# A change to a kernel

A Trainium2 kernel in raw Bass. Each change is traced through the code before it is run; then its result is given, and at the end why.

## The inputs

From the reference program:

~~~python
kernel_name = 'mk_xattn_seq_d2_seqx_r4_f9a3ee'
~~~

The reference program's inputs, by name, type and shape:

~~~text
x: float32 [128, 128, 256]
ctx_1024: float32 [128, 128, 256]
mask_1x1xSxS2_fk1: float32 [1, 1, 128, 128]
mask_Bx1x1xS2_fk0: float32 [128, 1, 1, 128]
L0_xattn_mask: float32 [256, 256]
L0_xattn_wq: float32 [128, 16, 3]
L0_xattn_wk: float32 [128, 16, 3]
L0_xattn_wv: float32 [128, 16, 3]
L0_xattn_gamma: float32 [128]
L0_xattn_beta: float32 [128]
L1_xattn_mha1_wq: float32 [256, 256]
L1_xattn_mha1_bq: float32 [256]
L1_xattn_mha1_wk: float32 [256, 256]
L1_xattn_mha1_bk: float32 [256]
L1_xattn_mha1_wv: float32 [256, 256]
L1_xattn_mha1_bv: float32 [256]
L1_xattn_mha1_wo: float32 [256, 256]
L1_xattn_mha1_bo: float32 [256]
L1_xattn_mha2_wq: float32 [256, 256]
L1_xattn_mha2_bq: float32 [256]
L1_xattn_mha2_wk: float32 [256, 256]
L1_xattn_mha2_bk: float32 [256]
L1_xattn_mha2_wv: float32 [256, 256]
L1_xattn_mha2_bv: float32 [256]
L1_xattn_mha2_wo: float32 [256, 256]
L1_xattn_mha2_bo: float32 [256]
L1_xattn_ffn_w1: float32 [256, 1024]
L1_xattn_ffn_b1: float32 [1024]
L1_xattn_ffn_w2: float32 [1024, 256]
L1_xattn_ffn_b2: float32 [256]
L1_xattn_ln1_g: float32 [256]
L1_xattn_ln1_b: float32 [256]
L1_xattn_ln2_g: float32 [256]
L1_xattn_ln2_b: float32 [256]
L1_xattn_ln3_g: float32 [256]
L1_xattn_ln3_b: float32 [256]
~~~

## The kernel

This version passes the check below. Parts that the changes do not touch are left out, as marked.

~~~python
from contextlib import ExitStack
import concourse.bass as bass
from concourse import mybir
F32 = mybir.dt.float32
BF16 = mybir.dt.bfloat16
ALU = mybir.AluOpType
ACT = mybir.ActivationFunctionType
P = 128
D = 16
TILES = 4
TOK = TILES * P
CHUNKS = 16
HI, MID, LO = range(3)
SLOTS = [(HI, HI), (HI, MID), (HI, LO), (MID, HI), (MID, MID), (LO, HI)]
STACK = len(SLOTS) * D
STACKED = STACK + 3
# ... lines 17 to 23 stand in the diff
        self.u = 2 * k + par
    def plus(self, n):
        at = self.par + n
        return Unit(self.k + at // 2, at % 2)
    def number(self):
        return self.u if isinstance(self.u, int) else None
def wait_sp(sp, sem, value, passed):
    if isinstance(value, int):
        wait(sp, sem, value)
    else:
        wait_apart(sp, sem, value, passed)
def wait(eng, sem, value):
    if isinstance(value, int) and value <= 0:
        return
    eng.wait_ge(sem, value)
def wait_apart(eng, sem, value, passed):
    eng.wait_ge(sem, value).then_inc(passed, 1)
def iterations(eng, n, before, after, body):
    assert n % 2 == 0
    first = 1
    last = max(n // 2 - (before + 1) // 2, first)
    for t in range(-before, 2 * first):
        body(Unit(t // 2, t % 2))
    if last > first:
        with eng.Fori(first, last) as k:
            body(Unit(k, 0))
# ... lines 50 to 55 stand in the diff
def reset(nc, sems):
    with nc.Block() as block:
        @block.gpsimd
        def _(pool):
            for s in sems:
                pool.sem_clear(s)
def constants(nc, top, l0, io, c):
    def sb(name, shape, dt=F32):
        c[name] = top.enter_context(nc.sbuf_tensor(name, shape, dt))
        return c[name]
# ... lines 66 to 68 left out
    L = io["x"].shape[2]
    LT = L // P
    NB = io["x"].shape[0]
    F = io["ffn_w1"].shape[1]
    ident = sb("ident", [P, P])
    identb = sb("identb", [P, P], BF16)
# ... lines 75 to 86 left out
    conv = {n: sb_l0(f"conv_{n}", [P, 3, P]) for n in "qkv"}
# ... lines 88 to 92 left out
    with ExitStack() as ctx:
        dense = {n: ctx.enter_context(nc.sbuf_tensor(f"dense_{n}", [P, 3, P], F32)) for n in "qk"}
        pad = ctx.enter_context(nc.sbuf_tensor("pad_rows", [P, P], F32))
        wo = {m: ctx.enter_context(nc.sbuf_tensor(f"setup_wo_{m}", [P, 2, L], F32)) for m in ("mha1", "mha2")}
# ... lines 97 to 103 left out
        turned = top.enter_context(nc.semaphore("masks_turned"))
# ... lines 105 to 179 left out
def attention(nc, top, c, io, phase):
    conv = phase == 0
    name = ("l0", "mha1", "mha2")[phase]
    H = 8 if conv else 16
    QUADS = H // 4
    KT = 2 if conv else 1
    BU = TILES // KT
# ... lines 187 to 200 stand in the diff
        sems = []
        def sem(n):
            sems.append(ctx.enter_context(nc.semaphore(f"{name}_{n}")))
            return sems[-1]
        if conv:
            x_pad = sb("x_pad", [P, 2, BU, L + 2])
            c_pad = sb("c_pad", [P, 2, BU, L + 2])
        else:
            xin = sb("xin", [P, 2, 2, TOK])
        if phase == 2:
            craw = sb("craw", [P, 2, TILES, L])
            cin = sb("cin", [P, 2, 2, TOK])
            pmask = sb("pmask", [P, 2, TILES, P])
        if not conv:
            wq, wk, wv, wo = (sb(n, [P, 2, L]) for n in ("wq", "wk", "wv", "wo"))
# ... lines 216 to 228 stand in the diff
        merged = sb("merged", [P, H * D])
        merged_t = sb("merged_t", [P, 2, P])
# ... lines 231 to 236 left out
        bank = [ctx.enter_context(nc.psum_tensor(f"{name}_bank{i}", [P, 512], F32)) for i in range(8)]
        work, sbank, tbank, pvbank, fbank = bank[0:2], bank[2:4], bank[4:6], bank[6], bank[7]
        const_ready, ones_ready = sem("const_ready"), sem("ones_ready")
        passed = {e: sem(f"passed_{e}") for e in ("pe", "act", "dve", "pool", "sp")}
        weights = sem("weights")
        xin_ld = [sem(f"xin_ld{i}") for i in range(2)]
        resid_ld = [sem(f"resid_ld{i}") for i in range(2)]
        pmask_ld = [sem(f"pmask_ld{i}") for i in range(2)]
# ... lines 245 to 259 stand in the diff
        turn_mm, recip_done, merged_done = sem("turn_mm"), sem("recip_done"), sem("merged_done")
        mt_mm, mt_out = sem("mt_mm"), sem("mt_out")
        out_mm = sem("out_mm")
# ... lines 263 to 269 stand in the diff
            c_units = io["ctx"].rearrange("(u b) c l -> u c b l", b=BU)
            out_rows = io["x1"].rearrange("(u b) s d -> u s b d", b=BU)
            out_cols = io["x1t"].rearrange("(u b) k p s -> u p (b k) s", b=BU)
# ... lines 273 to 275 left out
        else:
            src_t, src, dst, dst_t = (("x1t", "x1", "o1", "o1t"), ("o1t", "o1", "o2", "o2t"))[phase - 1]
# ... lines 278 to 280 left out
            out_rows = io[dst].rearrange("(u b) s d -> u s b d", b=BU)
            out_cols = io[dst_t].rearrange("(u b) k p s -> u p k b s", b=BU)
            bo = c[f"{name}_bo"]
# ... lines 284 to 313 stand in the diff
        block = running.enter_context(nc.Block())
        @block.sync
        def _(sp):
            if not conv:
# ... lines 318 to 325 stand in the diff
                else:
                    for kt in range(2):
                        sp.dma_start(xin[:, u.par, kt, :].rearrange("p (b s) -> p b s", b=BU),
                                     xt_units[u.u][:, kt]).then_inc(xin_ld[u.par], 16)
# ... lines 330 to 335 left out
            def load_resid(u):
                if conv:
                    wait_sp(sp, turn_mm, TILES * (u.u - 1), passed["sp"])
                else:
                    wait_sp(sp, z_done, TILES * (u.u - 1), passed["sp"])
                sp.dma_start(resid[:, u.par, :].rearrange("p (b d) -> p b d", b=BU),
# ... lines 342 to 359 stand in the diff
                else:
                    for kt in range(2):
                        sp.dma_start(out_cols[u.u][:, kt],
# ... lines 363 to 379 left out
        @block.tensor
        def _(pe):
# ... lines 382 to 487 stand in the diff
                for s in range(4):
                    mm = nc.tensor.matmul(pvbank[32 * s:32 * s + 32, q * P:(q + 1) * P],
                                          vals[:, u.par, (j // KT) * KT + kt, 4 * q + s, :],
                                          probs[:, i % 4, s * P:(s + 1) * P], start=(kt == 0), stop=(kt == KT - 1),
                                          tile_position=(0, 32 * s))
                mm.then_inc(att_pv, 1)
# ... lines 494 to 500 stand in the diff
                    mm = nc.tensor.transpose(fbank[:, q * P:(q + 1) * P], heads_out[:, j % 2, q * P:(q + 1) * P],
                                             c["ident"][:, :])
                if conv:
                    mm = nc.tensor.transpose(fbank[:, 2 * P:3 * P], resid[:, u.par, j * P:(j + 1) * P], c["ident"][:, :])
                mm.then_inc(turn_mm, 1)
            def turn_merged(u, j):
                pe.wait_ge(merged_done, TILES * u.u + j + 1)
                for a in range(2):
                    mm = nc.tensor.transpose(fbank[:, a * P:(a + 1) * P], merged[:, a * P:(a + 1) * P], c["ident"][:, :])
                mm.then_inc(mt_mm, 1)
            def output_step(u, j):
                pe.wait_ge(mt_out, TILES * u.u + j + 1)
# ... lines 513 to 550 stand in the diff
                        pv_step(t, i)
# ... lines 552 to 589 stand in the diff
                    wait_apart(act, att_mm, CHUNKS * u.u + i + 1, passed["act"])
                else:
                    act.wait_ge(att_masked, CHUNKS * u.u + i + 1)
                if phase == 2:
                    b = TILES * u.u + ATT[i][0]
                    ins = nc.scalar.activation(probs[:, i % 4, :], tbank[i % 2][:, :], ACT.Exp,
                                               bias=c["pad_bias"][:, bass.ds(b, 1)])
                else:
                    ins = nc.scalar.activation(probs[:, i % 4, :], tbank[i % 2][:, :], ACT.Exp)
                ins.then_inc(att_exp, 1)
# ... lines 600 to 638 stand in the diff
        @block.vector
        def _(dve):
            nc.vector.memset(vals[:, :, :, :, D:32], 0.0).then_inc(max_step, 1)
            dve.wait_ge(max_step, 1)
            nc.vector.memset(vals[:, :, :, :, D:D + 1], 1.0).then_inc(const_ready, 1)
# ... lines 644 to 647 left out
            def max_of(u, i):
                j, h0 = SCO[i]
                if phase == 2 and i == 0:
                    dve.wait_ge(pmask_ready, u.u + 1)
                wait(dve, score_max, CHUNKS * u.u + i - 1)
                wait_apart(dve, score_mm, CHUNKS * u.u + i + 1, passed["dve"])
# ... lines 654 to 676 stand in the diff
                if conv:
                    l0 = (j % 2) * P
                    mask = c["mask0t"][:, kt, l0:l0 + P]
                else:
                    mask = c["mask1t"][:, :]
                bank_ = tbank[i % 2][:, :].rearrange("p (s l) -> p s l", s=4)
                nc.vector.tensor_tensor(bank_, bank_, mask.unsqueeze(1).to_broadcast([P, 4, P]), ALU.add
                                        ).then_inc(att_masked, 1)
            def merge(u, j):
                n = TILES * u.u + j
                heads = fbank[:, 0:QUADS * P].rearrange("p (h e) -> p h e", e=32)
                dve.wait_ge(turn_mm, n + 1)
                nc.vector.reciprocal(recips[:, :].unsqueeze(2), heads[:, :, D:D + 1]).then_inc(recip_done, 1)
                dve.wait_ge(recip_done, n + 1)
                nc.vector.tensor_tensor(merged[:, :].rearrange("p (h d) -> p h d", d=D), heads[:, :, 0:D],
                                        recips[:, :].unsqueeze(2).to_broadcast([P, H, D]), ALU.mult
                                        ).then_inc(merged_done, 1)
# ... lines 694 to 700 stand in the diff
                    ins = nc.vector.tensor_tensor(z[:, r, :], fbank[:, 2 * P:3 * P], merged[:, :], ALU.add)
# ... lines 702 to 713 left out
            def normalise(u, j):
                n = TILES * u.u + j
                r = j % 2
                dve.wait_ge(rstd_done, n + 1)
                nc.vector.tensor_scalar(z[:, r, :], z[:, r, :], moments[:, r, 0:1], rstd[:, r, 0:1],
# ... lines 719 to 743 stand in the diff
            def pad_edges(u):
                wait_apart(pool, xin_ld[u.par], 16 * XIN_LOADS * (u.k + 1), passed["pool"])
                for buf in (x_pad, c_pad):
                    ins = nc.gpsimd.tensor_copy(buf[:, u.par, :, 0:L + 2:L + 1], buf[:, u.par, :, 2:L:L - 3])
                ins.then_inc(padded, 1)
# ... lines 749 to 753 left out
            def scale_pmask(u):
                wait_apart(pool, pmask_ld[u.par], 16 * (u.k + 1), passed["pool"])
                m = pmask[:, u.par, :, :]
# ... lines 757 to 763 stand in the diff
                n = HALVES * u.u + i
                rest = yproj[:, i % 2, :]
                pool.wait_ge(mid_done, n + 1)
                nc.gpsimd.tensor_tensor(parts[:, u.par, i, LO, :], rest, parts[:, u.par, i, MID, :], ALU.subtract
                                        ).then_inc(split_done, 1)
            def power(u, j):
                n = TILES * u.u + j
                r = j % 2
                pool.wait_ge(var_done, n + 1)
                nc.gpsimd.tensor_tensor(rstd[:, r, :], moments[:, r, 1:2], c["minus_half"][:, :], ALU.pow
                                        ).then_inc(rstd_done, 1)
            def affine(u, j):
# ... lines 776 to 780 left out
                nc.gpsimd.tensor_tensor(row, z[:, j % 2, :], ln_g[:, 0:W], ALU.mult).then_inc(scaled, 1)
                pool.wait_ge(scaled, n + 1)
                nc.gpsimd.tensor_tensor(row, row, ln_b[:, 0:W], ALU.add).then_inc(y_done, 1)
            def body(t):
# ... lines 785 to 804 stand in the diff
        reset(nc, sems)
def feed_forward(nc, top, c, io):
    NB, _, L = io["x"].shape
    F = io["ffn_w1"].shape[1]
    FT = F // P
    N = NB // TILES
    EPS = 1e-6
    with ExitStack() as ctx:
        def sb(n, shape, dt=F32):
            return ctx.enter_context(nc.sbuf_tensor(f"ffn_{n}", shape, dt))
        def sem(n):
            return ctx.enter_context(nc.semaphore(f"ffn_{n}"))
        w1, w2 = sb("w1", [P, 2, F]), sb("w2", [P, FT, L])
        xin = sb("xin", [P, 2, 2, TOK])
# ... lines 819 to 823 left out
        hbank = [ctx.enter_context(nc.psum_tensor(f"ffn_h{i}", [P, 512], F32)) for i in range(4)]
        obank = [ctx.enter_context(nc.psum_tensor(f"ffn_o{i}", [P, 512], F32)) for i in range(4)]
        weights = sem("weights")
        xin_ld = [sem(f"xin_ld{i}") for i in range(2)]
# ... lines 828 to 831 left out
        z_done, stats_done, moments_done, var_done, rstd_done = (
            sem("z_done"), sem("stats_done"), sem("moments_done"), sem("var_done"), sem("rstd_done"))
        normed, scaled, y_done = sem("normed"), sem("scaled"), sem("y_done")
        passed, passed_sp = sem("passed_dve"), sem("passed_sp")
# ... lines 836 to 971 left out
    NB, S, L = arrays["in_x"].shape
# ... lines 973 to 979 left out
~~~

## The check

Each version is built for the chip and then run in the instruction-level simulator with its race detector on. The run must end, and the outputs must be finite and agree with the reference within bounds. A version can fail by a data race, a semaphore race, a deadlock, NaN or inf, wrong values, a read of memory that it has not written, or a refusal by the build. The simulator fills memory that was never written with NaN and refuses most reads of bytes that still belong to an earlier tile. The race detector takes semaphore waits and drains, with what follows from them, as order. Queue order serves between TensorE's matmuls and transposes, except in the row-tile case below; on another engine it does not order a compute instruction's write after an earlier compute instruction's read, whatever the distance. It also counts as data races, when nothing orders them, two engines on one PSUM bank and 32-partition quadrant, reads included; two matmuls from different row tiles of one tiling mode into one bank and quadrant; and two Pool instructions in which different Q7 cores both read or both write the same 16 partitions, the cores being counted from each operand's start partition. A wait on an engine's compute instruction covers its earlier compute instructions. Most reads of SBUF or PSUM bytes last written under another tensor's name are refused, padding included.

## Change 1, to the kernel above

~~~diff
--- before.py
+++ after.py
@@ -17,7 +17,23 @@
 MASKED = -1.0e9
 LOWEST = -3.0e38
 PV_LAG = 2
-F_AT = (7, 8, 9, 11, 8, 10)
+FINISH = ({"turn": 6, "merge": 7, "norm": 7, "normalise": 9},
+          {"turn": 6, "merge": 7, "turn_merged": 7, "output": 8, "norm": 9, "normalise": 11})
+SCORE_SLOTS = ([5 + i * 13 // 15 for i in range(CHUNKS)], [6 + i * 12 // 15 for i in range(CHUNKS)],
+               [6 + i * 12 // 15 for i in range(CHUNKS)])
+WORK = (
+    [((0,), "values", 1, 0), ((1,), "values", 1, 1), ((2,), "turn_y", -1, 2), ((4,), "max", 0, 1),
+     ((6,), "turn_y", -1, 3), ((7, 8), "project", 2, 0), ((9, 10), "project", 2, 1), ((10,), "turn_y", 0, 0),
+     ((13,), "max", 1, 0), ((14,), "turn_y", 0, 1)],
+    [((0,), "values", 1, 0), ((2,), "values", 1, 1), ((4,), "turn_y", -1, 2), ((4,), "max", 0, 1),
+     ((5,), "project", 2, 0), ((7,), "project", 2, 1), ((8,), "turn_y", -1, 3),
+     ((9,), "project", 2, 2), ((11,), "project", 2, 3), ((12,), "turn_y", 0, 0), ((14,), "max", 1, 0),
+     ((15,), "turn_y", 0, 1)],
+    [((0,), "values", 1, 0), ((2,), "values", 1, 1), ((3,), "context", 2, 0), ((4,), "turn_y", -1, 2),
+     ((4,), "max", 0, 1), ((5,), "project", 2, 0), ((6,), "context", 2, 1), ((7,), "project", 2, 1),
+     ((8,), "turn_y", -1, 3), ((9,), "project", 2, 2), ((11,), "project", 2, 3), ((12,), "turn_y", 0, 0),
+     ((14,), "max", 1, 0), ((15,), "turn_y", 0, 1)],
+)
 class Unit:
     def __init__(self, k, par):
         self.k, self.par = k, par
@@ -50,6 +66,35 @@
             body(Unit(k, 1))
     for t in range(2 * last, n + after):
         body(Unit(t // 2, t % 2))
+class WorkBanks:
+    def __init__(self, uses, n):
+        self.uses, self.n = uses, n
+        self.at = {(what, step): (i, off) for i, (_, what, off, step) in enumerate(uses)}
+        assert len(uses) % 2 == 0
+    def bank(self, what, step):
+        return self.at[what, step][0] % 2
+    def before(self, t, place):
+        if t.number() is None:
+            return len(self.uses) * t.u + place + self.before(Unit(1, 0), 0) - 2 * len(self.uses)
+        return sum(0 <= i + off < self.n for i in range(-3, t.u + 1)
+                   for p, (_, _, off, _) in enumerate(self.uses) if i < t.u or p < place)
+    def number(self, u, what, step):
+        place, off = self.at[what, step]
+        return self.before(u.plus(-off), place)
+    def free(self, u, what, step):
+        place, off = self.at[what, step]
+        t, place = u.plus(-off), place - 2
+        while t.number() is None or t.number() >= -3:
+            if place < 0:
+                t, place = t.plus(-1), place + len(self.uses)
+            elif exists(t.plus(self.uses[place][2]), self.n):
+                return self.before(t, place) + 1
+            else:
+                place -= 2
+        return 0
+    def in_slot(self, t, slot):
+        return [(t.plus(off), what, step, slots.index(slot), len(slots))
+                for slots, what, off, step in self.uses if slot in slots and exists(t.plus(off), self.n)]
 def exists(unit, n):
     at = unit.number()
     return at is None or 0 <= at < n
@@ -187,14 +232,13 @@
     N = io["x"].shape[0] // BU
     GROUPS = H // 8
     HALVES = 2 * GROUPS
-    VSTEPS = 1 if conv else 2
+    VSTEPS = 2
     W = P if conv else 2 * P
     SCALE = 8.0 ** -0.5 if conv else float(D) ** -0.5
     EPS = 1e-5 if conv else 1e-6
     L = io["x"].shape[2]
     KEYS = KT * P
     SH = 512 // KEYS
-    TT = P // 1
     with ExitStack() as ctx:
         def sb(n, shape, dt=F32):
             return ctx.enter_context(nc.sbuf_tensor(f"{name}_{n}", shape, dt))
@@ -216,13 +260,13 @@
         resid = sb("resid", [P, 2, TILES * W])
         yproj = sb("yproj", [P, 2, TOK])
         parts = sb("parts", [P, 2, HALVES, 3, TOK], BF16)
-        stack = sb("stack", [P, 2, 2, H, TOK], BF16)
+        stack = sb("stack", [P, 2, 2 * H, TOK], BF16)
         vals = sb("vals", [P, 2, TILES, H, 32])
         junk = sb("junk", [P, 2, 512], BF16)
         maxes = sb("maxes", [P, TILES, H])
         max_rest = sb("max_rest", [P, TILES, H])
         max_parts = sb("max_parts", [P, TILES, 3, H], BF16)
-        max_rows = sb("max_rows", [3 * H, TOK], BF16)
+        max_rows = sb("max_rows", [3 * H, 2 * P], BF16)
         probs = sb("probs", [P, 4, 512])
         heads_out = sb("heads_out", [P, 2, QUADS * P])
         recips = sb("recips", [P, H])
@@ -245,15 +289,12 @@
         padded = sem("padded")
         pmask_ready = sem("pmask_ready")
         resid_ready = sem("resid_ready")
-        ctx_mm, ctx_out = sem("ctx_mm"), sem("ctx_out")
-        proj_mm, proj_out = sem("proj_mm"), sem("proj_out")
+        work_mm, work_out = sem("work_mm"), sem("work_out")
         mid_done = sem("mid_done")
         rest_step, split_done = sem("rest_step"), sem("split_done")
-        val_mm, val_out = sem("val_mm"), sem("val_out")
-        stack_in = [[sem(f"stack_in{p}{g}") for g in range(GROUPS)] for p in range(2)]
+        stack_in = [sem(f"stack_in{p}") for p in range(2)]
         score_mm, score_max = sem("score_mm"), sem("score_max")
         max_step, max_split = sem("max_step"), sem("max_split")
-        max_mm, max_out = sem("max_mm"), sem("max_out")
         max_in = [sem(f"max_in{i}") for i in range(2)]
         att_mm, att_masked, att_exp, att_pv = sem("att_mm"), sem("att_masked"), sem("att_exp"), sem("att_pv")
         heads_done = sem("heads_done")
@@ -263,7 +304,6 @@
         z_done, stats_done, moments_done, var_done, rstd_done = (
             sem("z_done"), sem("stats_done"), sem("moments_done"), sem("var_done"), sem("rstd_done"))
         normed, scaled, y_done = sem("normed"), sem("scaled"), sem("y_done")
-        yt_mm, yt_out = sem("yt_mm"), sem("yt_out")
         stored = [sem(f"stored{i}") for i in range(2)]
         if conv:
             x_units = io["x"].rearrange("(u b) c l -> u c b l", b=BU)
@@ -284,30 +324,38 @@
             ln_g, ln_b, ln_gc, ln_bc = (c[f"ln{phase}_{n}"] for n in ("g", "b", "gc", "bc"))
         mask2_units = io["mask2"].rearrange("(u b) i j m -> u (b i j m)", b=TILES) if phase == 2 else None
         XIN_LOADS = 2 if conv else (2 if phase == 1 else 3)
-        HALF_SIDE = [(g, side) for g in range(GROUPS) for side in range(2)]
+        HALF_SIDE = [(g, side) for side in range(2) for g in range(GROUPS)]
+        FILLS = [(s, pair[0], (0, 1)) for s, pair in enumerate(SLOTS) if conv and pair[0] == pair[1]]
+        FILLS += [(s, pair[side], (side,)) for s, pair in enumerate(SLOTS) for side in range(2)
+                  if not (conv and pair[0] == pair[1])]
+        def place(side, h):
+            return 2 * h + side if conv else H * side + 2 * (h % 8) + h // 8
+        def side_of(sides):
+            if len(sides) == 2:
+                return slice(0, 2 * H)
+            return slice(sides[0], 2 * H, 2) if conv else slice(H * sides[0], H * sides[0] + H)
         def att_chunks():
             return [(j, q, kt) for j in range(TILES) for q in range(QUADS) for kt in range(KT)]
-        def score_chunks():
-            return [(j, h) for g in range(GROUPS) for j in range(TILES) for h in range(8 * g, 8 * g + 8, SH)]
-        ATT, SCO = att_chunks(), score_chunks()
+        ATT = att_chunks()
+        SCO = [(j, h) for j in range(TILES) for h in range(0, H, SH)]
         assert len(ATT) == len(SCO) == CHUNKS
-        SCORE_SLOT = [5 + i // 2 for i in range(CHUNKS)]
-        MAX_SLOT = 14
-        NORM_STEP = 4 if conv else 5
-        V_SLOT = range(VSTEPS)
-        C_SLOT = [2, 3]
-        P_SLOT = [4, 5, 7, 9] if not conv else [2, 4]
-        def finish_at(slot, step):
-            for off in (0, -1):
-                for j in range(TILES):
-                    if 4 * j + F_AT[step] == slot - 16 * off:
-                        return off, j
-            return None
-        def all_finish(n, t, slot, step):
-            at = finish_at(slot, step)
-            if at and exists(t.plus(at[0]), n):
-                return t.plus(at[0]), at[1]
-            return None
+        SCORE_SLOT, finish = SCORE_SLOTS[phase], FINISH[not conv]
+        banks = WorkBanks(WORK[phase], N)
+        P_SLOT = [slots[-1] for slots, what, _, _ in WORK[phase] if what == "project"]
+        def scores_in(t, slot):
+            return [(t.plus(off), i) for off in (0, 1) for i in range(CHUNKS)
+                    if SCORE_SLOT[i] == slot + 16 * (1 - off) and exists(t.plus(off), N)]
+        def splits_in(t, slot):
+            return [(t.plus(off), half) for off in (0, 1) for half in range(2)
+                    if SCORE_SLOT[8 * half + 7] + 1 == slot + 16 * (1 - off) and exists(t.plus(off), N)]
+        def finish_in(t, slot, step):
+            return [(t.plus(off), j) for off in (0, -1) for j in range(TILES)
+                    if 4 * j + finish[step] == slot - 16 * off and exists(t.plus(off), N)]
+        def work_count(u, what, step):
+            return banks.number(u, what, step) + 1
+        def turned(u, j, back=0):
+            v, i = u.plus((j - back) // TILES), (j - back) % TILES
+            return work_count(v, "turn_y", i) if exists(v, N) else 0
         def projected(u, i):
             return HALVES * u.u + i + 1
         running = ExitStack()
@@ -318,8 +366,8 @@
                 for t, n in ((wq, "wq"), (wk, "wk"), (wv, "wv"), (wo, "wo")):
                     sp.dma_start(t[:, :, :], io[f"{name}_{n}"].rearrange("(k p) n -> p k n", p=P)).then_inc(weights, 16)
             def load(u):
-                wait_sp(sp, proj_mm, projected(u.plus(-2), HALVES - 1), passed["sp"])
-                wait_sp(sp, val_mm, VSTEPS * (u.u - 1), passed["sp"])
+                if exists(u.plus(-2), N):
+                    wait_sp(sp, work_mm, work_count(u.plus(-2), "values", VSTEPS - 1), passed["sp"])
                 if conv:
                     sp.dma_start(x_pad[:, u.par, :, 1:L + 1], x_units[u.u]).then_inc(xin_ld[u.par], 16)
                     sp.dma_start(c_pad[:, u.par, :, 1:L + 1], c_units[u.u]).then_inc(xin_ld[u.par], 16)
@@ -342,18 +390,18 @@
                              res_units[u.u]).then_inc(resid_ld[u.par], 16)
             def fill_stack(u):
                 wait_sp(sp, att_mm, CHUNKS * (u.u - 1), passed["sp"])
-                for i, (g, side) in enumerate(HALF_SIDE):
-                    wait_sp(sp, split_done, projected(u, i), passed["sp"])
-                    for s, pair in enumerate(SLOTS):
-                        sp.dma_start(stack[s * D:(s + 1) * D, u.par, side, 8 * g:8 * g + 8, :],
-                                     parts[:, u.par, i, pair[side], :]).then_inc(stack_in[u.par][g], 16)
+                wait_sp(sp, split_done, projected(u, HALVES - 1), passed["sp"])
+                for s, part, sides in FILLS:
+                    sp.dma_start(stack[s * D:(s + 1) * D, u.par, side_of(sides), :],
+                                 parts[:, u.par, GROUPS * sides[0]:GROUPS * (sides[-1] + 1), part, :]
+                                 ).then_inc(stack_in[u.par], 16)
             def store(u):
                 wait_sp(sp, y_done, TILES * (u.u + 1), passed["sp"])
                 if conv:
                     sp.dma_start(out_cols[u.u], y[:, u.par, :, :]).then_inc(stored[u.par], 16)
                 else:
                     sp.dma_start(out_rows[u.u], y[:, u.par, :, :]).then_inc(stored[u.par], 16)
-                wait_sp(sp, yt_out, TILES * (u.u + 1), passed["sp"])
+                wait_sp(sp, work_out, turned(u, TILES - 1), passed["sp"])
                 if conv:
                     sp.dma_start(out_rows[u.u], y_t[:, u.par, :].rearrange("p (b d) -> p b d", b=BU)
                                  ).then_inc(stored[u.par], 16)
@@ -382,106 +430,86 @@
             if not conv:
                 pe.wait_ge(weights, 16 * 4)
             pe.wait_ge(const_ready, 1)
-            def context_step(u, i):
+            def context_step(u, i, bank_):
                 if i == 0:
                     pe.wait_ge(xin_ld[u.par], 16 * XIN_LOADS * (u.k + 1))
-                wait(pe, val_out, VSTEPS * (u.u - 1) + i + 1 if not isinstance(u.u, int) or u.u >= 1 else 0)
                 for j in range(TILES):
-                    mm = nc.tensor.transpose(work[i][:, j * P:(j + 1) * P], craw[:, u.par, j, i * P:(i + 1) * P],
+                    mm = nc.tensor.transpose(bank_[:, j * P:(j + 1) * P], craw[:, u.par, j, i * P:(i + 1) * P],
                                              c["ident"][:, :])
-                mm.then_inc(ctx_mm, 1)
-            def project_step(u, i):
+                mm.then_inc(work_mm, 1)
+            def project_step(u, i, bank_, piece, pieces):
                 g, side = HALF_SIDE[i]
-                if i == 0:
+                if piece == 0:
+                    if i == 0 and conv:
+                        pe.wait_ge(padded, u.u + 1)
+                    elif i == 0 and phase == 1:
+                        pe.wait_ge(xin_ld[u.par], 16 * XIN_LOADS * (u.k + 1))
+                    elif side == 1 and g == 0 and phase == 2:
+                        pe.wait_ge(work_out, work_count(u, "context", 1))
+                taps = 3 if conv else 2
+                for tap in range(taps * piece // pieces, taps * (piece + 1) // pieces):
                     if conv:
-                        pe.wait_ge(padded, u.u + 1)
-                    elif phase == 1:
-                        pe.wait_ge(xin_ld[u.par], 16 * XIN_LOADS * (u.k + 1))
-                if i >= 2:
-                    pe.wait_ge(proj_out, projected(u, i - 2))
-                elif phase == 2:
-                    pe.wait_ge(ctx_out, 2 * u.u + i + 1)
-                    if i == 0:
-                        pe.wait_ge(ctx_out, 2 * u.u + 2)
-                elif phase == 1:
-                    wait(pe, val_out, VSTEPS * (u.u - 1) + i + 1 if u.number() != 0 else 0)
-                elif i == 0:
-                    wait(pe, val_out, u.u)
-                else:
-                    wait(pe, max_out, u.u - 1)
-                if conv:
-                    src = (x_pad, c_pad)[side]
-                    for tap in range(3):
-                        mm = nc.tensor.matmul(work[i % 2][:, :].rearrange("p (b l) -> p b l", b=BU),
-                                              c["conv"]["qk"[side]][:, tap, :], src[:, u.par, :, tap:tap + L],
-                                              start=(tap == 0), stop=(tap == 2))
-                else:
-                    w = (wq, wk)[side]
-                    src = cin if phase == 2 and side == 1 else xin
-                    for kt in range(2):
-                        mm = nc.tensor.matmul(work[i % 2][:, :], w[:, kt, g * P:(g + 1) * P], src[:, u.par, kt, :],
-                                              start=(kt == 0), stop=(kt == 1))
-                mm.then_inc(proj_mm, 1)
-            def value_step(u, i):
-                if conv:
-                    pe.wait_ge(proj_out, projected(u, 0))
-                    for j in range(TILES):
+                        mm = nc.tensor.matmul(bank_[:, :].rearrange("p (b l) -> p b l", b=BU),
+                                              c["conv"]["qk"[side]][:, tap, :],
+                                              (x_pad, c_pad)[side][:, u.par, :, tap:tap + L],
+                                              start=(tap == 0), stop=(tap == taps - 1))
+                    else:
+                        src = cin if phase == 2 and side == 1 else xin
+                        mm = nc.tensor.matmul(bank_[:, :], (wq, wk)[side][:, tap, g * P:(g + 1) * P],
+                                              src[:, u.par, tap, :], start=(tap == 0), stop=(tap == taps - 1))
+                if piece == pieces - 1:
+                    mm.then_inc(work_mm, 1)
+            def value_step(u, i, bank_):
+                for j in range(2):
+                    if conv:
                         for tap in range(3):
-                            at = (j % 2) * P + tap
-                            mm = nc.tensor.matmul(work[0][:, j * P:(j + 1) * P], c_pad[:, u.par, j // 2, at:at + P],
+                            at = j * P + tap
+                            mm = nc.tensor.matmul(bank_[:, j * P:(j + 1) * P], c_pad[:, u.par, i, at:at + P],
                                                   c["conv"]["v"][:, tap, :], start=(tap == 0), stop=(tap == 2))
-                else:
-                    pe.wait_ge(proj_out, projected(u, 2 + i))
-                    if i == 1:
-                        wait(pe, max_out, u.u)
-                    src = cin if phase == 2 else xin
-                    for j in range(2):
-                        tile = 2 * i + j
+                    else:
+                        at = (2 * i + j) * P
                         for kt in range(2):
-                            mm = nc.tensor.matmul(work[i][:, j * L:(j + 1) * L], src[:, u.par, kt, tile * P:(tile + 1) * P],
+                            mm = nc.tensor.matmul(bank_[:, j * L:(j + 1) * L],
+                                                  (cin if phase == 2 else xin)[:, u.par, kt, at:at + P],
                                                   wv[:, kt, :], start=(kt == 0), stop=(kt == 1))
-                mm.then_inc(val_mm, 1)
+                mm.then_inc(work_mm, 1)
             def score_step(u, i):
                 j, h0 = SCO[i]
-                if j == 0 and h0 % 8 == 0:
-                    g = h0 // 8
-                    pe.wait_ge(stack_in[u.par][g], 16 * 2 * len(SLOTS) * (u.k + 1))
+                if i == 0:
+                    pe.wait_ge(stack_in[u.par], 16 * len(FILLS) * (u.k + 1))
                 wait(pe, score_max, CHUNKS * u.u + i - 1)
                 first = (j // KT) * KT * P
                 for s in range(SH):
+                    h = h0 + s
                     mm = nc.tensor.matmul(sbank[i % 2][:, s * KEYS:(s + 1) * KEYS],
-                                          stack[0:STACK, u.par, 0, h0 + s, j * P:(j + 1) * P],
-                                          stack[0:STACK, u.par, 1, h0 + s, first:first + KEYS], start=True, stop=True)
+                                          stack[0:STACK, u.par, place(0, h), j * P:(j + 1) * P],
+                                          stack[0:STACK, u.par, place(1, h), first:first + KEYS], start=True, stop=True)
                 mm.then_inc(score_mm, 1)
-            def max_turn(u):
-                if exists(u.plus(1), N):
-                    pe.wait_ge(proj_out, projected(u.plus(1), HALVES - 1))
-                elif not conv:
-                    pe.wait_ge(val_out, VSTEPS * (u.u + 1))
-                else:
-                    wait(pe, max_out, u.u)
-                wait_apart(pe, max_split, u.u + 1, passed["pe"])
-                for j in range(TILES):
-                    mm = nc.tensor.transpose(work[1][0:3 * H, j * 64:(j + 1) * 64].bitcast(BF16),
-                                             max_parts[:, j, :, :].rearrange("p a h -> p (a h)"), c["identb"][:, :])
-                mm.then_inc(max_mm, 1)
+            def max_turn(u, half, bank_):
+                wait_apart(pe, max_split, 2 * u.u + half + 1, passed["pe"])
+                for j in range(2):
+                    mm = nc.tensor.transpose(bank_[0:3 * H, j * 64:(j + 1) * 64].bitcast(BF16),
+                                             max_parts[:, 2 * half + j, :, :].rearrange("p a h -> p (a h)"),
+                                             c["identb"][:, :])
+                mm.then_inc(work_mm, 1)
             def attend_step(u, i):
                 j, q, kt = ATT[i]
-                if i == 0:
-                    pe.wait_ge(max_in[u.par], 16 * (u.k + 1))
-                    if u.number() == 0:
+                if i % 8 == 0:
+                    pe.wait_ge(max_in[i // 8], 16 * (u.u + 1))
+                    if u.number() == 0 and i == 0:
                         pe.wait_ge(ones_ready, 2)
                 wait(pe, att_exp, CHUNKS * u.u + i - 1)
                 key = ((j // KT) * KT + kt) * P
                 for s in range(4):
                     h = 4 * q + s
-                    mm = nc.tensor.matmul(tbank[i % 2][:, s * P:(s + 1) * P], stack[0:STACKED, u.par, 1, h, key:key + P],
-                                          stack[0:STACKED, u.par, 0, h, j * P:(j + 1) * P], start=True, stop=True)
+                    mm = nc.tensor.matmul(tbank[i % 2][:, s * P:(s + 1) * P],
+                                          stack[0:STACKED, u.par, place(1, h), key:key + P],
+                                          stack[0:STACKED, u.par, place(0, h), j * P:(j + 1) * P], start=True, stop=True)
                 mm.then_inc(att_mm, 1)
             def pv_step(u, i):
                 j, q, kt = ATT[i]
                 if i == 0:
-                    pe.wait_ge(val_out, VSTEPS * (u.u + 1))
+                    pe.wait_ge(work_out, work_count(u, "values", VSTEPS - 1))
                 if i % 4 == 0:
                     wait(pe, heads_done, TILES * u.u + j)
                 pe.wait_ge(att_exp, CHUNKS * u.u + i + 1)
@@ -494,7 +522,7 @@
             def turn_heads(u, j):
                 n = TILES * u.u + j
                 pe.wait_ge(heads_done, n + 1)
-                wait(pe, yt_out, n)
+                wait(pe, z_done, n)
                 if conv and j == 0:
                     pe.wait_ge(resid_ld[u.par], 16 * (u.k + 1))
                 for q in range(QUADS):
@@ -513,38 +541,40 @@
                 for a in range(2):
                     mm = nc.tensor.matmul(fbank[:, 0:L], merged_t[:, a, :], wo[:, a, :], start=(a == 0), stop=(a == 1))
                 mm.then_inc(out_mm, 1)
-            def turn_y(u, j):
+            def turn_y(u, j, bank_):
                 pe.wait_ge(normed, TILES * u.u + j + 1)
                 for a in range(W // P):
-                    mm = nc.tensor.transpose(fbank[:, a * P:(a + 1) * P], z[:, j % 2, a * P:(a + 1) * P],
+                    mm = nc.tensor.transpose(bank_[:, a * P:(a + 1) * P], z[:, j % 2, a * P:(a + 1) * P],
                                              c["ident"][:, :])
-                mm.then_inc(yt_mm, 1)
+                mm.then_inc(work_mm, 1)
             def body(t):
                 for slot in range(16):
-                    if slot in V_SLOT and exists(t.plus(1), N):
-                        value_step(t.plus(1), V_SLOT.index(slot))
-                    if phase == 2 and slot in C_SLOT and exists(t.plus(2), N):
-                        context_step(t.plus(2), C_SLOT.index(slot))
-                    if slot in P_SLOT and exists(t.plus(2), N):
-                        project_step(t.plus(2), P_SLOT.index(slot))
-                    if exists(t.plus(1), N):
-                        for i in range(CHUNKS):
-                            if SCORE_SLOT[i] == slot:
-                                score_step(t.plus(1), i)
-                        if slot == MAX_SLOT:
-                            max_turn(t.plus(1))
                     if exists(t, N):
                         attend_step(t, slot)
                         if slot >= PV_LAG:
                             pv_step(t, slot - PV_LAG)
-                    if at := all_finish(N, t, slot, 3):
-                        turn_y(*at)
+                    for u, i in scores_in(t, slot):
+                        score_step(u, i)
+                    for u, what, step, piece, pieces in banks.in_slot(t, slot):
+                        bank_ = work[banks.bank(what, step)]
+                        if piece == 0:
+                            wait(pe, work_out, banks.free(u, what, step))
+                        if what == "project":
+                            project_step(u, step, bank_, piece, pieces)
+                        elif what == "values":
+                            value_step(u, step, bank_)
+                        elif what == "context":
+                            context_step(u, step, bank_)
+                        elif what == "max":
+                            max_turn(u, step, bank_)
+                        else:
+                            turn_y(u, step, bank_)
                     if not conv:
-                        if at := all_finish(N, t, slot, 2):
+                        for at in finish_in(t, slot, "output"):
                             output_step(*at)
-                        if at := all_finish(N, t, slot, 1):
+                        for at in finish_in(t, slot, "turn_merged"):
                             turn_merged(*at)
-                    if at := all_finish(N, t, slot, 0):
+                    for at in finish_in(t, slot, "turn"):
                         turn_heads(*at)
                 if exists(t, N):
                     for i in range(CHUNKS - PV_LAG, CHUNKS):
@@ -552,38 +582,34 @@
             iterations(pe, N, 2, 1, body)
         @block.scalar
         def _(act):
-            def context_out(u, i):
-                act.wait_ge(ctx_mm, 2 * u.u + i + 1)
-                nc.scalar.activation(cin[:, u.par, i, :], work[i][:, :], ACT.Copy).then_inc(ctx_out, 1)
-            def project_out(u, i):
+            def context_out(u, i, bank_):
+                nc.scalar.activation(cin[:, u.par, i, :], bank_[:, :], ACT.Copy).then_inc(work_out, 1)
+            def project_out(u, i, bank_):
                 g, side = HALF_SIDE[i]
-                act.wait_ge(proj_mm, projected(u, i))
                 wait(act, split_done, projected(u, i) - 2)
                 if i == 0:
-                    for gg in range(GROUPS):
-                        wait(act, stack_in[u.par][gg], 16 * 2 * len(SLOTS) * u.k)
+                    wait(act, stack_in[u.par], 16 * len(FILLS) * u.k)
                 args = {"scale": SCALE if side == 0 else 1.0}
                 if not conv:
                     args["bias"] = ((c["bq"], c["bk"])[side])[name][:, g:g + 1]
                 for out in (yproj[:, i % 2, :], parts[:, u.par, i, HI, :]):
-                    last = nc.scalar.activation(out, work[i % 2][:, :], ACT.Identity, **args)
-                last.then_inc(proj_out, 1)
-            def value_out(u, i):
-                act.wait_ge(val_mm, VSTEPS * u.u + i + 1)
+                    last = nc.scalar.activation(out, bank_[:, :], ACT.Identity, **args)
+                last.then_inc(work_out, 1)
+            def value_out(u, i, bank_):
                 if i == 0:
                     wait(act, att_pv, CHUNKS * (u.u - 1))
-                n = TILES // VSTEPS
-                nc.scalar.activation(vals[:, u.par, i * n:(i + 1) * n, :, 0:D],
-                                     work[i][:, :].rearrange("p (j h d) -> p j h d", j=n, d=D), ACT.Copy
-                                     ).then_inc(val_out, 1)
-            def max_rows_out(u):
-                act.wait_ge(max_mm, u.u + 1)
-                if u.number() != 0:
-                    p = u.plus(-1)
-                    act.wait_ge(max_in[p.par], 16 * (p.k + 1))
-                nc.scalar.activation(max_rows[:, :], work[1][0:3 * H, 0:256].bitcast(BF16), ACT.Copy).then_inc(max_out, 1)
-                act.wait_ge(max_out, u.u + 1)
-                act.dma_start(stack[STACK:STACKED, u.par, 0, :, :], max_rows[:, :]).then_inc(max_in[u.par], 16)
+                nc.scalar.activation(vals[:, u.par, 2 * i:2 * i + 2, :, 0:D],
+                                     bank_[:, 0:2 * H * D].rearrange("p (j h d) -> p j h d", j=2, d=D), ACT.Copy
+                                     ).then_inc(work_out, 1)
+            def max_rows_out(u, half, bank_):
+                if half == 1:
+                    act.wait_ge(max_in[0], 16 * (u.u + 1))
+                else:
+                    wait(act, max_in[1], 16 * u.u)
+                nc.scalar.activation(max_rows[:, :], bank_[0:3 * H, 0:P].bitcast(BF16), ACT.Copy).then_inc(work_out, 1)
+                act.wait_ge(work_out, work_count(u, "max", half))
+                act.dma_start(stack[STACK:STACKED, u.par, side_of((0,)), 2 * half * P:2 * (half + 1) * P], max_rows[:, :]
+                              ).then_inc(max_in[half], 16)
             def exp_step(u, i):
                 wait(act, att_pv, CHUNKS * u.u + i - 3)
                 if phase == 2:
@@ -600,39 +626,35 @@
             def heads_copy(u, j):
                 act.wait_ge(att_pv, CHUNKS * u.u + 4 * j + 4)
                 wait(act, turn_mm, TILES * u.u + j - 1)
-                nc.scalar.activation(heads_out[:, j % 2, :], pvbank[:, 0:QUADS * P], ACT.Copy).then_inc(heads_done, 1)
+                nc.scalar.activation(heads_out[:, j % 2, :], pvbank[:, 0:QUADS * P], ACT.Copy
+                                     ).then_inc(heads_done, 1)
             def merged_out(u, j):
                 act.wait_ge(mt_mm, TILES * u.u + j + 1)
                 nc.scalar.activation(merged_t[:, :, :], fbank[:, 0:2 * P].rearrange("p (a s) -> p a s", a=2), ACT.Copy
                                      ).then_inc(mt_out, 1)
-            def y_out(u, j):
-                act.wait_ge(yt_mm, TILES * u.u + j + 1)
+            def y_out(u, j, bank_):
                 if j == 0:
                     wait(act, stored[u.par], 16 * (2 if conv else 3) * u.k)
                 for a in range(W // P):
                     last = nc.scalar.activation(y_t[:, u.par, a * TOK + j * P:a * TOK + (j + 1) * P],
-                                                fbank[:, a * P:(a + 1) * P], ACT.Identity,
+                                                bank_[:, a * P:(a + 1) * P], ACT.Identity,
                                                 scale=ln_gc[:, a:a + 1], bias=ln_bc[:, a:a + 1])
-                last.then_inc(yt_out, 1)
+                last.then_inc(work_out, 1)
             def body(t):
                 for slot in range(16):
-                    if slot in V_SLOT and exists(t.plus(1), N):
-                        value_out(t.plus(1), V_SLOT.index(slot))
-                    if phase == 2 and slot in C_SLOT and exists(t.plus(2), N):
-                        context_out(t.plus(2), C_SLOT.index(slot))
-                    if slot in P_SLOT and exists(t.plus(2), N):
-                        project_out(t.plus(2), P_SLOT.index(slot))
-                    if slot == MAX_SLOT and exists(t.plus(1), N):
-                        max_rows_out(t.plus(1))
                     if exists(t, N):
-                        exp_step(t, slot)
                         if slot >= PV_LAG + 3 and (slot - PV_LAG - 3) % 4 == 0:
                             heads_copy(t, (slot - PV_LAG - 3) // 4)
-                    if at := all_finish(N, t, slot, 3):
-                        y_out(*at)
+                        exp_step(t, slot)
                     if not conv:
-                        if at := all_finish(N, t, slot, 1):
+                        for at in finish_in(t, slot, "turn_merged"):
                             merged_out(*at)
+                    for u, what, step, piece, pieces in banks.in_slot(t, slot):
+                        if piece == pieces - 1:
+                            bank_ = work[banks.bank(what, step)]
+                            act.wait_ge(work_mm, work_count(u, what, step))
+                            {"project": project_out, "values": value_out, "context": context_out,
+                             "max": max_rows_out, "turn_y": y_out}[what](u, step, bank_)
                 if exists(t, N):
                     heads_copy(t, TILES - 1)
             iterations(act, N, 2, 1, body)
@@ -654,23 +676,27 @@
                 mask = c["mask0"][:, j % 2, :] if conv else (c["mask1"][:, :] if phase == 1 else pmask[:, u.par, j, :])
                 for s in range(SH):
                     cols = slice(s * KEYS, (s + 1) * KEYS)
+                    h = h0 + s
+                    col = (h % 8) * GROUPS + h // 8
                     ins = nc.vector.tensor_tensor_reduce(
                         out=junk[:, i % 2, cols], in0=sbank[i % 2][:, cols], in1=mask, scale=1.0, scalar=LOWEST,
-                        op0=ALU.add, op1=ALU.max, accum_out=maxes[:, j, h0 + s:h0 + s + 1])
+                        op0=ALU.add, op1=ALU.max, accum_out=maxes[:, j, col:col + 1])
                 ins.then_inc(score_max, 1)
-            def split_max(u):
-                dve.wait_ge(score_max, CHUNKS * (u.u + 1))
-                wait(dve, max_mm, u.u)
-                nc.vector.tensor_scalar(max_parts[:, :, HI, :], maxes[:, :, :], -1.0, None, ALU.mult).then_inc(max_step, 1)
-                dve.wait_ge(max_step, 3 * u.u + 2)
-                nc.vector.scalar_tensor_tensor(out=max_rest[:, :, :], in0=maxes[:, :, :], scalar=-1.0,
-                                               in1=max_parts[:, :, HI, :], op0=ALU.mult, op1=ALU.subtract
+            def split_max(u, half):
+                steps = 3 * (2 * u.u + half) + 1
+                m, rest = maxes[:, 2 * half:2 * half + 2, :], max_rest[:, 2 * half:2 * half + 2, :]
+                hi, mid, lo = (max_parts[:, 2 * half:2 * half + 2, part, :] for part in range(3))
+                dve.wait_ge(score_max, CHUNKS * u.u + 8 * half + 8)
+                if exists(u.plus(-1), N):
+                    dve.wait_ge(work_mm, work_count(u.plus(-1), "max", half))
+                nc.vector.tensor_scalar(hi, m, -1.0, None, ALU.mult).then_inc(max_step, 1)
+                dve.wait_ge(max_step, steps + 1)
+                nc.vector.scalar_tensor_tensor(out=rest, in0=m, scalar=-1.0, in1=hi, op0=ALU.mult, op1=ALU.subtract
                                                ).then_inc(max_step, 1)
-                dve.wait_ge(max_step, 3 * u.u + 3)
-                nc.vector.tensor_copy(max_parts[:, :, MID, :], max_rest[:, :, :]).then_inc(max_step, 1)
-                dve.wait_ge(max_step, 3 * u.u + 4)
-                nc.vector.tensor_tensor(max_parts[:, :, LO, :], max_rest[:, :, :], max_parts[:, :, MID, :], ALU.subtract
-                                        ).then_inc(max_split, 1)
+                dve.wait_ge(max_step, steps + 2)
+                nc.vector.tensor_copy(mid, rest).then_inc(max_step, 1)
+                dve.wait_ge(max_step, steps + 3)
+                nc.vector.tensor_tensor(lo, rest, mid, ALU.subtract).then_inc(max_split, 1)
             def mask_scores(u, i):
                 j, q, kt = ATT[i]
                 dve.wait_ge(att_mm, CHUNKS * u.u + i + 1)
@@ -694,7 +720,7 @@
             def norm(u, j):
                 n = TILES * u.u + j
                 r = j % 2
-                wait(dve, yt_mm, n - 1)
+                wait(dve, work_mm, turned(u, j, 2))
                 wait(dve, scaled, n - 1)
                 if conv:
                     dve.wait_ge(merged_done, n + 1)
@@ -719,25 +745,20 @@
                                         ALU.subtract, ALU.mult).then_inc(normed, 1)
             def body(t):
                 for slot in range(16):
-                    if exists(t.plus(1), N):
-                        for i in range(CHUNKS):
-                            if SCORE_SLOT[i] == slot:
-                                max_of(t.plus(1), i)
-                        if slot == MAX_SLOT - 1:
-                            split_max(t.plus(1))
                     if exists(t, N) and phase != 2:
                         mask_scores(t, slot)
+                    for at in splits_in(t, slot):
+                        split_max(*at)
+                    for at in finish_in(t, slot, "merge"):
+                        merge(*at)
+                    for at in finish_in(t, slot, "norm"):
+                        norm(*at)
+                    for at in finish_in(t, slot, "normalise"):
+                        normalise(*at)
+                    for u, i in scores_in(t, slot):
+                        max_of(u, i)
                     if slot - 1 in P_SLOT and exists(t.plus(2), N):
                         mid_part(t.plus(2), P_SLOT.index(slot - 1))
-                    if not conv:
-                        if at := all_finish(N, t, slot, 2):
-                            norm(*at)
-                    if at := all_finish(N, t, slot, NORM_STEP):
-                        normalise(*at)
-                    if at := all_finish(N, t, slot, 0):
-                        merge(*at)
-                        if conv:
-                            norm(*at)
             iterations(dve, N, 2, 1, body)
         @block.gpsimd
         def _(pool):
@@ -757,7 +778,7 @@
                 nc.gpsimd.tensor_scalar(m, m, MASKED, None, ALU.mult).then_inc(pmask_ready, 1)
             def first_rest(u, i):
                 n = HALVES * u.u + i
-                pool.wait_ge(proj_out, n + 1)
+                pool.wait_ge(work_out, work_count(u, "project", i))
                 rest = yproj[:, i % 2, :]
                 nc.gpsimd.tensor_tensor(rest, rest, parts[:, u.par, i, HI, :], ALU.subtract).then_inc(rest_step, 1)
             def low_part(u, i):
@@ -785,20 +806,20 @@
                 if not conv and exists(t, N):
                     add_bias(t)
                 for slot in range(16):
+                    for at in finish_in(t, slot, "norm"):
+                        power(*at)
                     if slot in P_SLOT and exists(t.plus(2), N):
                         first_rest(t.plus(2), P_SLOT.index(slot))
                     if slot - 1 in P_SLOT and exists(t.plus(2), N):
                         low_part(t.plus(2), P_SLOT.index(slot - 1))
-                    if at := all_finish(N, t, slot, 0 if conv else 2):
-                        power(*at)
-                    if at := all_finish(N, t, slot, NORM_STEP):
+                    for at in finish_in(t, slot, "normalise"):
                         affine(*at)
                     if slot == 15 and phase == 2 and exists(t.plus(2), N):
                         scale_pmask(t.plus(2))
                     if slot == 15 and conv and exists(t.plus(3), N):
                         pad_edges(t.plus(3))
             for p in range(2):
-                nc.gpsimd.memset(stack[STACK:STACKED, p, 1, :, :], 1.0).then_inc(ones_ready, 1)
+                nc.gpsimd.memset(stack[STACK:STACKED, p, side_of((1,)), :], 1.0).then_inc(ones_ready, 1)
                 pool.wait_ge(ones_ready, p + 1)
             iterations(pool, N, 3, 1, body)
         running.close()
~~~

### Trace

1. Hunks in order.
   - Constants: `F_AT` becomes `FINISH`, `SCORE_SLOTS` and `WORK`.
   - `WorkBanks`: computes counts and banks for the two `work` PSUM banks.
   - Shapes: `VSTEPS = 2`; `stack` becomes `[P,2,2*H,TOK]`, `max_rows` `[3*H,2*P]`.
   - Semaphores: `work_mm`/`work_out` replace the ctx, proj, val, max and yt pairs; `stack_in` has one per parity, `max_in` one per half.
   - Layout: `HALF_SIDE` reordered; `FILLS`, `place` and `side_of` added; `SCO` is tile-major.
   - SP: `load`, `fill_stack` and `store` waits.
   - PE: work steps, split projection, half max turns; `turn_y` leaves `fbank`.
   - ACT: one wait per use, two max DMAs.
   - DVE: `maxes` column order, `split_max` per half, body order.
   - Pool: `first_rest` wait, body order, strided ones memset.

2. Does each work count match the issue order? Phase 0 has ten uses at slots 0,1,2,4,6,(7,8),(9,10),10,13,14. The second projection increments at slot 10, ahead of `turn_y` in the same slot, because `in_slot` follows list order. Banks alternate by place: 0,1,0,1,... Projection 0 (place 5, bank 1) stays open over slots 7 and 8, and no other bank 1 use falls between. Phase 1 has 12 uses and phase 2 has 14, both even. Order and banks agree.

3. Is the symbolic formula exact? `len(self.uses) * t.u + place + self.before(Unit(1, 0), 0) - 2 * len(self.uses)` assumes full iterations. At iteration 1, offsets -1 to 2 give units 0 to 3, all present. PE's `Fori` ends at t = n-3, where offset 2 gives n-1, which exists. Back references reach t-1, so 1 at t = 2. `split_max` for half 0 of u = t+1 names iteration t-1; half 1 of u = t names t-1. `norm` of tile 3 (u = t-1) names `turn_y` 1 in t-1. All are exact.

4. Can a PE bank be overwritten early? `wait(pe, work_out, banks.free(...))` waits for the last existing use at place-2. Phase 0 slot 10 `turn_y` (place 7) waits for place 5, drained at slot 8. `max` at slot 13 (place 8) waits for place 6, drained at slot 10. ACT increments after its last read, so reader and writer are ordered per bank.

5. Do the layouts agree? Conv fill with both sides: the source flat row is (8d+h)*2+side; the destination is 16d + (2h+side), the same. Non-conv: source (8d+h%8)*2+g; destination 16d + 2(h%8)+g, which is `place` less `H*side`. `parts` index is GROUPS*side+g, matching the new `HALF_SIDE`. `maxes` column (h%8)*GROUPS + h//8 follows the same order, so the `max_rows` rows land on the right heads. `FILLS` holds 10 conv entries, 12 otherwise; every wait uses `16 * len(FILLS)`.

6. Would the builder take the fill DMA? Source `[128,2,512]` and destination `[16,16,512]` have equal counts but a finer common split, 16x8x2x512. The earlier DMA already paired `[16,8,512]` with `[128,512]`, so unequal shapes pass. Here the destination rows are contiguous. The Trainium skill does not give a limit on DMA dimensions that would refuse this. It remains an open risk; no printed line shows a refusal.

7. Are scores and maxima in time? Phase 0 score slots run from 5 to 18; i = 7 is at 11 and i = 15 at slot 2 of the next iteration. Splits fall at 12 and 3, turns at 13 and 4. `attend_step` waits `max_in[0]` at slot 0 and `max_in[1]` at slot 8. Phases 1 and 2 also put i = 7 at 11 and i = 15 at 18. A second score in a slot needs only the maximum two back, issued in an earlier slot. No cycle.

8. Is `max_rows` reused safely? Half 1 waits `max_in[0]` at 16*(u+1), half 0 waits `max_in[1]` at 16*u, so the previous DMA has landed. The Trainium skill's DMA page says the full 16 means the data has landed and warns of two DMAs sharing one semaphore; here each half's semaphore has one DMA in flight. The next `max_in[0]` DMA is issued in iteration u slot 13 after `exp_step`, which follows PE's wait for u. Stack rows 96 to 98 of u-2 have been read, since ACT's exps of u-2 waited on their attends.

9. Does `turn_heads` overwrite `fbank`? It now waits `z_done` n. In conv `norm` reads columns 2P:3P and follows `merge` on DVE; its completion covers the merge. In non-conv the `z` instruction is in left-out lines. `turn_merged` follows `merged_done`, output follows `mt_out`. `merged`, read by `norm`, is rewritten by the next `merge` only after `turn_mm`, itself after `z_done`; that orders the DVE write after the read.

10. Does z survive? Conv `norm` j=2 (slot 15) waits `turn_y` 0 (slot 10); j=0 (slot 7) waits the previous unit's `turn_y` 2 (slot 2). Non-conv j=3 (slot 5) waits `turn_y` 1 (slot 15 before). `wait(dve, scaled, n - 1)` covers Pool. `y_out` j=0 waits `stored`.

11. DVE same-engine reuse: `split_max` steps are 3*(2u+half)+1, with the initial memset counted. `maxes` is read by the first two operations; the wait at steps+2 retires them before any later `max_of`. `max_parts` waits the previous unit's max turn. Closed.

12. Inputs: `load(u)` waits `values` of u-2, issued after that unit's projections, so older reads are done. Phase 2's `cin` write follows work_mm of a context step after those values. Projection 2 (slot 9) waits for context 1 (slot 6). `value_out` waits att_pv 16*(u-1), protecting `vals`.

13. Cross-engine cycles: ACT slot 7 `merged_out` needs PE's `turn_merged`; PE there waits only for place 3, drained at slot 4, and DVE's `merge`, which needs `turn_heads` of slot 6. The normalise slots 9, 13, 1, 5 precede turns 10, 14, 2, 6. Pool's power precedes its projection work. The chain advances.

14. The ones memset starts at partition 96, covers side 1 for both parities, and `ones_ready` at 2 gates the first attend. The strided side-0 DMA leaves those rows alone.

15. No fault has been found. The riskiest new access is the two-half reuse of `max_rows`, closed by `wait(act, max_in[1], 16 * u.u)` and its half-1 partner; the remaining doubt is the builder's handling of the wider fill DMA. The forecast is a pass.

Verdict before the run: it passes the check (chance of passing: 73 in 100).

### Result

The version passed the check.

## Why change 1 passed

A near version failed with a data race:

~~~text
PsumBankConflict: PSUM bank conflict (core 0): Activation READ(l0_bank0) and the earlier PE WRITE(l0_bank0) both use PSUM bank 0, partitions 0-31, and nothing orders them: the earlier instruction is PE instruction #18 and engine Activation is only synchronized with PE instructions through #16.
Prior Instruction I-445 :  PE Matmult out=[dt.float32@l0_bank0_set:[[512, 128], [1, 128]]] in=[dt.float32@conv_v_set+128:[[384, 128], [1, 128]], dt.float32@l0_c_pad_set+1:[[1032, 128], [1, 128]]] start_tensor_calc=False stop_tensor_calc=False tile_size=(128, 128) tile_position=(0, 0) 
[cut]
~~~

From that version to this one (the hunks that bear on the fault; 3 others are left out):

~~~diff
--- before.py
+++ after.py
@@ -82,4 +82,15 @@
         place, off = self.at[what, step]
         return self.before(u.plus(-off), place)
+    def free(self, u, what, step):
+        place, off = self.at[what, step]
+        t, place = u.plus(-off), place - 2
+        while t.number() is None or t.number() >= -3:
+            if place < 0:
+                t, place = t.plus(-1), place + len(self.uses)
+            elif exists(t.plus(self.uses[place][2]), self.n):
+                return self.before(t, place) + 1
+            else:
+                place -= 2
+        return 0
     def in_slot(self, t, slot):
         return [(t.plus(off), what, step, slots.index(slot), len(slots))
@@ -551,5 +559,5 @@
                         bank_ = work[banks.bank(what, step)]
                         if piece == 0:
-                            wait(pe, work_out, banks.number(u, what, step) - 1)
+                            wait(pe, work_out, banks.free(u, what, step))
                         if what == "project":
                             project_step(u, step, bank_, piece, pieces)
~~~

The easiest place to break is the reuse of the two `work` banks while uses are missing at the start. A bank follows from list position (`self.at[what, step][0] % 2`), but `work_out` counts only uses that exist.

In phase 0, iteration -2 holds just two projections: place 5 on bank 1 (count 1) and place 6 on bank 0 (count 2). Iteration -1 opens with `values` at place 0, bank 0, whose number is 2.

The near version waited for `banks.number(u, what, step) - 1`, that is 1, so only the bank 1 projection had been drained. ACT could still be reading bank 0 in `project_out` while the value matmul wrote it. The message fits: a PE write of `l0_bank0` from `conv_v` and `l0_c_pad`, against an Activation read of `l0_bank0`. The pair with that projection's read is likely, since the reading instruction is not printed.

`free` steps back by two places within the same bank, skips place 8 of iteration -2 (unit -1 does not exist), finds place 6 and returns 1 + 1 = 2. That wait orders write after read. The message supplies the deciding rule, and the Trainium skill's PSUM page agrees: two engines on one bank and quadrant need ordering. The page gives a hardware error for a real overlap; no chip run is shown.

The trace in hindsight. Step 4 decided the bank question with the right line, `banks.free(...)`, but tested only full iterations (places 7 and 8 of phase 0); the prologue, where the near version broke, was never run. Step 15 then named `max_rows` as riskiest.

One step is false. Step 13, "PE there waits only for place 3": that bank wait is phase 1's. In phase 2 slot 7 holds place 7, which waits for place 5, drained at slot 5; and `attend_step` also waits on `att_exp` there. No cycle follows.

Step 9 rested on left-out lines for the non-conv `z`. The pass settles step 6's doubt about the builder and the fill DMA.

To carry over. When several uses share alternating PSUM banks under one counter, run the bank-free wait through the first iterations, where absent uses make "two counts ago" a different bank from "two places ago".
